# A change to a kernel

A Trainium2 kernel in Tile for eight cores. Each change is traced through the code before it is run; then its result is given, and at the end why.

## The inputs

From the reference program:

~~~python
kernel_name = 'mk_seq_preln_d1_jaxref_r4_e9ffb5'
~~~

The reference program's inputs, by name, type and shape, before any split over the cores:

~~~text
L0_attn_x: bfloat16 [2, 2048, 256]
L0_attn_Wq: bfloat16 [256, 256]
L0_attn_bq: bfloat16 [256]
L0_attn_Wk: bfloat16 [256, 256]
L0_attn_bk: bfloat16 [256]
L0_attn_Wv: bfloat16 [256, 256]
L0_attn_bv: bfloat16 [256]
L0_attn_Wo: bfloat16 [256, 256]
L0_attn_bo: bfloat16 [256]
L0_attn_decay_params: bfloat16 [16, 2]
L0_attn_mix_weights: bfloat16 [16, 2]
L0_ffn_W1: bfloat16 [1024, 256]
L0_ffn_b1: bfloat16 [1024]
L0_ffn_W2: bfloat16 [256, 1024]
L0_ffn_b2: bfloat16 [256]
~~~

## The kernel

This version passes the check below.

~~~python
from concourse import mybir, bass
F = mybir.dt.float32
B = mybir.dt.bfloat16
A = mybir.AluOpType
AF = mybir.ActivationFunctionType
AX = mybir.AxisListType
ET = mybir.EngineType
PSUM = bass.MemoryType.PSUM
SHIFT = 50.0
EPS = 1e-5
def input_shard_spec():
    g = ("core_b", "hbm")
    return {
        "L0_attn_Wq": (g, None), "L0_attn_Wk": (g, None), "L0_attn_Wv": (g, None),
        "L0_attn_bq": (g,), "L0_attn_bk": (g,),
        "L0_attn_decay_params": (g, None), "L0_attn_mix_weights": (g, None),
    }
def kernel(tc, ins, outs):
    nc = tc.nc
    out = outs[0]
    x = ins["L0_attn_x"]
    G = [list(range(8))]
    pools = []
    def pool(**kw):
        p = tc.tile_pool(**kw)
        pools.append(p)
        return p.__enter__()
    cst = pool(name="cst", bufs=1)
    wrk = pool(name="wrk", bufs=2)
    ppool = pool(name="pp", bufs=6)
    spool = pool(name="sps", bufs=2, space=PSUM)
    opool = pool(name="ops", bufs=1, space=PSUM)
    mpool = pool(name="mps", bufs=1, space=PSUM)
    def misc(shape, dt=F, name="m"):
        return mpool.tile(shape, dt, name=name, tag="misc")
    nmm = [0]
    class PE:
        @staticmethod
        def matmul(*a, **k):
            nmm[0] += 1
            return nc.tensor.matmul(*a, **k)
        @staticmethod
        def transpose(*a, **k):
            nmm[0] += 1
            return nc.tensor.transpose(*a, **k)
    pid = nc.sync.partition_id()
    bat = (pid >> 2).with_bounds(min_val=0, max_val=1)
    xb = [cst.tile([128, 4, 256], B, name=f"xb{i}") for i in range(4)]
    xv = x.rearrange("b (n t p) c -> (b n) p t c", n=4, t=4, p=128)
    def load_x(i):
        nc.sync.dma_start(out=xb[i][:], in_=xv[bass.ds(bat * 4 + i, 1)].rearrange("o p t c -> (o p) t c"))
    def vec(name):
        return ins["L0_" + name].rearrange("(o c) -> o c", o=1)
    pf = cst.tile([128, 2, 4, 2], B, name="pf")
    wqkv = cst.tile([64, 3, 256], B, name="wqkv")
    brow = cst.tile([128, 2, 64], B, name="brow")
    load_x(0)
    for k, nm in enumerate(("decay_params", "mix_weights")):
        nc.scalar.dma_start(out=pf[:, k].rearrange("p h n -> p (h n)"),
                            in_=ins["L0_attn_" + nm].rearrange("(o h) n -> o (h n)", o=1).broadcast_to([128, 8]))
    nc.scalar.dma_start(out=wqkv[:, 1, :], in_=ins["L0_attn_Wk"][:, :])
    nc.scalar.dma_start(out=wqkv[:, 0, :], in_=ins["L0_attn_Wq"][:, :])
    nc.scalar.preload_act_table_set("natural_log_exp_and_others")
    nc.gpsimd.dma_start(out=brow[:, 1, :], in_=vec("attn_bk").broadcast_to([128, 64]))
    nc.gpsimd.dma_start(out=brow[:, 0, :], in_=vec("attn_bq").broadcast_to([128, 64]))
    nc.gpsimd.dma_start(out=wqkv[:, 2, :], in_=ins["L0_attn_Wv"][:, :])
    for i in range(1, 4):
        load_x(i)
    wo_ld = cst.tile([128, 2, 256], B, name="wo_ld")
    nc.sync.dma_start(out=wo_ld[:], in_=ins["L0_attn_Wo"].rearrange("(a p) c -> p a c", p=128))
    w1_ld = cst.tile([128, 8, 256], B, name="w1_ld")
    nc.sync.dma_start(out=w1_ld[:], in_=ins["L0_ffn_W1"].rearrange("(a p) c -> p a c", p=128))
    w2_ld = cst.tile([128, 2, 1024], B, name="w2_ld")
    nc.sync.dma_start(out=w2_ld[:], in_=ins["L0_ffn_W2"].rearrange("(a p) c -> p a c", p=128))
    borow = cst.tile([1, 256], B, name="borow")
    bvrow = cst.tile([1, 16, 16], B, name="bvrow")
    b1row = cst.tile([8, 128], B, name="b1row")
    b2row = cst.tile([1, 256], B, name="b2row")
    nc.sync.dma_start(out=borow[:], in_=vec("attn_bo"))
    nc.sync.dma_start(out=bvrow[:].rearrange("p a b -> p (a b)"), in_=vec("attn_bv"))
    nc.sync.dma_start(out=b1row[:], in_=ins["L0_ffn_b1"].rearrange("(k p) -> k p", p=128))
    nc.sync.dma_start(out=b2row[:], in_=vec("ffn_b2"))
    xres = cst.tile([128, 4, 256], B, name="xres")
    for b in range(2):
        nc.sync.dma_start(
            out=xres[64 * b:64 * b + 64],
            in_=x[b].rearrange("(i r t) c -> r t i c", i=4, r=8, t=64)[bass.ds(pid, 1)].rearrange(
                "o t i c -> (o t) i c"))
    ident = cst.tile([128, 128], B, name="ident")
    onesb = cst.tile([128, 512], B, name="onesb")
    epst = cst.tile([128, 1], F, name="epst")
    tio = cst.tile([128, 512], F, name="tio")
    tir = cst.tile([128, 512], F, name="tir")
    dio = cst.tile([128, 128], F, name="dio")
    dab = cst.tile([128, 128], F, name="dab")
    vaug = cst.tile([128, 16, 4, 32], B, name="vaug")
    nc.vector.memset(onesb[:], 1.0)
    nc.vector.memset(epst[:], EPS)
    nc.gpsimd.affine_select(out=ident[:], in_=onesb[:, 0:128], pattern=[[-1, 128]], compare_op=A.is_equal,
                            fill=0.0, base=0, channel_multiplier=1)
    nc.gpsimd.iota(dio[:], pattern=[[1, 128]], base=0, channel_multiplier=-1, allow_small_or_imprecise_dtypes=True)
    nc.gpsimd.iota(tio[:], pattern=[[1, 512]], base=0, channel_multiplier=0, allow_small_or_imprecise_dtypes=True)
    nc.gpsimd.iota(tir[:], pattern=[[-1, 512]], base=512, channel_multiplier=0, allow_small_or_imprecise_dtypes=True)
    nc.vector.memset(vaug[:, :, :, 16:32], 1.0)
    qraw = [cst.tile([128, 512], B, name=f"qraw{i}") for i in range(4)]
    qup = [cst.tile([128, 512], B, name=f"qup{i}") for i in range(4)]
    qdn = [cst.tile([128, 512], B, name=f"qdn{i}") for i in range(4)]
    qdg = [cst.tile([128, 4, 512], B, name=f"qdg{i}") for i in range(4)]
    kraw = [cst.tile([128, 512], B, name=f"kraw{i}") for i in range(4)]
    k1a = [cst.tile([128, 512], B, name=f"k1a{i}") for i in range(4)]
    k1b = [cst.tile([128, 512], B, name=f"k1b{i}") for i in range(4)]
    xnT = [cst.tile([128, 2, 512], B, name=f"xnT{i}") for i in range(4)]
    ka = {}
    kb = {}
    wT = cst.tile([128, 2, 2, 4, 2, 16], B, name="wT")
    wvT = cst.tile([128, 2, 64], B, name="wvT")
    UP = cst.tile([128, 512], B, name="UP")
    DN = cst.tile([128, 512], B, name="DN")
    C = cst.tile([128, 2], F, name="C")
    mask = cst.tile([128, 4, 128], F, name="mask")
    woT = cst.tile([128, 4, 256], B, name="woT")
    w1T = cst.tile([128, 2, 1024], B, name="w1T")
    w2T = cst.tile([128, 8, 256], B, name="w2T")
    xrb = cst.tile([128, 4, 256], F, name="xrb")
    b2b = cst.tile([128, 256], F, name="b2b")
    b1c = cst.tile([128, 8], F, name="b1c")
    lnst = [cst.tile([128, 4, 6], F, name=f"lnst{i}") for i in range(4)]
    lnmv = cst.tile([128, 4, 4, 2], F, name="lnmv")
    lnrs = cst.tile([128, 4, 4], F, name="lnrs")
    xn = [cst.tile([128, 4, 256], B, name=f"xn{i}") for i in range(4)]
    def stats(i):
        for t in range(4):
            nc.vector.bn_stats(lnst[i][:, t, :], xb[i][:, t, :])
        for t in range(4):
            nc.vector.bn_aggr(lnmv[:, i, t, :], lnst[i][:, t, :])
    def rstd(i):
        nc.scalar.activation(lnrs[:, i, :], lnmv[:, i, :, 1], AF.Ln, bias=epst[:])
        nc.scalar.activation(lnrs[:, i, :], lnrs[:, i, :], AF.Exp, scale=-0.5)
    def norm(i):
        for t in range(4):
            nc.vector.tensor_scalar(xn[i][:, t, :], xb[i][:, t, :], lnmv[:, i, t, 0:1], lnrs[:, i, t:t + 1],
                                    A.subtract, A.mult)
    pcol = cst.tile([128, 8], F, name="pcol")
    mix4, qbc, kbc = pcol[:, 4:5], pcol[:, 2:3], pcol[:, 3:4]
    def prep_start():
        V = nc.vector
        pr = cst.tile([128, 2, 4, 2], F, name="pr")
        dpc = cst.tile([128, 4, 2], F, name="dpc")
        mxx = cst.tile([128, 4, 1], F, name="mxx")
        mex = cst.tile([128, 4, 2], F, name="mex")
        eex = cst.tile([128, 4, 2], F, name="eex")
        msum = cst.tile([128, 4, 1], F, name="msum")
        sel8 = cst.tile([128, 8], F, name="sel8")
        sel64 = cst.tile([128, 4, 16], F, name="sel64")
        psel = cst.tile([128, 2, 8], F, name="psel")
        bsel = cst.tile([128, 2, 64], F, name="bsel")
        V.tensor_scalar(dpc[:], pf[:, 0], 0.01, 0.9999, A.max, A.min)
        nc.scalar.activation(pr[:, 0], dpc[:], AF.Ln)
        V.tensor_tensor(mxx[:], pf[:, 1, :, 0:1], pf[:, 1, :, 1:2], A.max)
        V.tensor_tensor(mex[:], pf[:, 1], mxx[:].broadcast_to([128, 4, 2]), A.subtract)
        nc.scalar.activation(eex[:], mex[:], AF.Exp)
        V.tensor_reduce(sel8[:], ident[:].rearrange("p (k d) -> p k d", d=16), AX.X, A.add)
        V.tensor_tensor(msum[:], eex[:, :, 0:1], eex[:, :, 1:2], A.add)
        nc.scalar.activation(msum[:], msum[:], AF.Ln)
        idv = ident[:].rearrange("p (h n d) -> p h n d", h=4, n=2)
        V.tensor_tensor(sel64[:], idv[:, :, 0, :], idv[:, :, 1, :], A.add)
        V.tensor_tensor(pr[:, 1], mex[:], msum[:].broadcast_to([128, 4, 2]), A.subtract)
        prv = pr[:].rearrange("p k h n -> p k (h n)")
        V.tensor_tensor(psel[:], prv, sel8[:].unsqueeze(1).broadcast_to([128, 2, 8]), A.mult)
        V.tensor_reduce(pcol[:, 0:2], psel[:], AX.X, A.add)
        lncol = pcol[:, 0:1]
        nc.scalar.activation(UP[:], tio[:], AF.Exp, scale=lncol)
        V.scalar_tensor_tensor(dab[:], dio[:], -1.0, dio[:], A.mult, A.max)
        stats(0)
        rstd(0)
        nc.scalar.activation(mix4, pcol[:, 1:2], AF.Exp, bias=-1.3862943611198906)
        nc.scalar.activation(DN[:], tir[:], AF.Exp, scale=lncol)
        mk8 = cst.tile([128, 4, 2, 128], F, name="mk8")
        for h in range(2):
            for n in range(2):
                nc.scalar.activation(mk8[:, h, n], dab[:], AF.Exp, scale=pr[:, 0, h, n:n + 1],
                                     bias=pr[:, 1, h, n:n + 1])
        wps = spool.tile([128, 3, 512], F, name="wps", tag="S")
        wpb = wps[:, 0, :].bitcast(B)
        for _ in range(8):
            warm(wps[:, 1, :])
        for i in (1, 0):
            for e in range(2):
                o = (i * 2 + e) * 64
                PE.transpose(wpb[:, o:o + 64], wqkv[:, i, e * 128:e * 128 + 128], ident[0:64, 0:64])
        src = wpb[:, 0:256].rearrange("p (a h d) -> p a h d", a=4, h=4)
        wTv = wT[:].rearrange("p a b h n d -> p (a b) h n d")
        for n in range(2):
            V.tensor_copy(wTv[:, :, :, n, :], src)
        for _ in range(8):
            warm(wps[:, 1, :])
        norm(0)
        ps = spool.tile([128, 3, 512], F, name="ps0", tag="S")
        tp, qp, kp = ps[:, 0, :].bitcast(B), ps[:, 1, :], ps[:, 2, :]
        for t in range(4):
            for e in range(2):
                o = e * 512 + t * 128
                PE.transpose(tp[:, o:o + 128], xn[0][:, t, e * 128:e * 128 + 128], ident[:])
        V.tensor_tensor(bsel[:], brow[:], sel64[:].rearrange("p h d -> p (h d)").unsqueeze(1).broadcast_to(
            [128, 2, 64]), A.mult)
        V.tensor_copy(xnT[0][:, 0, :], tp[:, 0:512])
        nc.scalar.activation(xnT[0][:, 1, :], tp[:, 512:1024], AF.Copy)
        V.tensor_reduce(pcol[:, 2:4], bsel[:], AX.X, A.add)
        for kind, pp in ((1, kp), (0, qp)):
            for e in range(2):
                PE.matmul(pp, lhsT=wT[:, kind, e].rearrange("p h n d -> p (h n d)"),
                                 rhs=xnT[0][:, e, :], start=(e == 0), stop=(e == 1))
        stats(1)
        for h in range(2, 4):
            for n in range(2):
                nc.scalar.activation(mk8[:, h, n], dab[:], AF.Exp, scale=pr[:, 0, h, n:n + 1],
                                     bias=pr[:, 1, h, n:n + 1])
        V.tensor_scalar(kraw[0][:], kp, kbc, mix4, A.add, A.mult)
        nc.scalar.activation(qraw[0][:], qp, AF.Identity, bias=qbc)
        diag_k(0, V)
        for e in range(2):
            o = (4 + e) * 64
            PE.transpose(wpb[:, o:o + 64], wqkv[:, 2, e * 128:e * 128 + 128], ident[0:64, 0:64])
        V.tensor_tensor(mask[:], mk8[:, :, 0, :], mk8[:, :, 1, :], A.add)
        diag_q(0, V)
        V.tensor_copy(wvT[:].rearrange("p a b -> p (a b)"), wpb[:, 256:384])
        rstd(1)
        nc.scalar.activation(C[:, 0:1], lncol, AF.Exp, scale=512.0)
        nc.scalar.activation(C[:, 1:2], lncol, AF.Exp, scale=1024.0)
        norm(1)
    def warm(ps, n=512):
        PE.matmul(ps[:, 0:n], lhsT=onesb[:, 0:128], rhs=onesb[:, 0:n], start=True, stop=True)
    def diag_k(i, eng):
        kv4 = kraw[i][:].rearrange("p (a c) -> p a c", a=4)
        eng.tensor_tensor(k1a[i][:].rearrange("p (a c) -> p a c", a=4), kv4,
                          DN[:, 384:512].unsqueeze(1).broadcast_to([128, 4, 128]), A.mult)
        eng.tensor_tensor(k1b[i][:].rearrange("p (a c) -> p a c", a=4), kv4,
                          UP[:, 0:128].unsqueeze(1).broadcast_to([128, 4, 128]), A.mult)
    def diag_q(i, eng):
        for c in range(4):
            if c < 3:
                eng.tensor_tensor(qdg[i][:, c, 128 * (c + 1):512], qraw[i][:, 128 * (c + 1):512],
                                  UP[:, 0:128 * (3 - c)], A.mult)
            if c > 0:
                eng.tensor_tensor(qdg[i][:, c, 0:128 * c], qraw[i][:, 0:128 * c],
                                  DN[:, 512 - 128 * c:512], A.mult)
    def kver(i, a, m):
        d = ka if a else kb
        if (i, 0) not in d:
            t = cst.tile([128, 512], B, name=f"k{'a' if a else 'b'}{i}_0")
            nc.vector.tensor_tensor(t[:], kraw[i][:], DN[:] if a else UP[:], A.mult)
            d[i, 0] = t
        if (i, m) not in d:
            t = cst.tile([128, 512], B, name=f"k{'a' if a else 'b'}{i}_{m}")
            nc.vector.tensor_scalar(t[:], d[i, 0][:], C[:, m - 1:m], None, A.mult)
            d[i, m] = t
    def vproj(i):
        vp = misc([128, 4, 64], name="vp")
        for t in range(4):
            for e in range(2):
                PE.matmul(vp[:, t, :], lhsT=xnT[i][:, e, t * 128:t * 128 + 128], rhs=wvT[:, e, :],
                                 start=(e == 0), stop=(e == 1))
        return nc.vector.tensor_copy(vaug[:, 4 * i:4 * i + 4, :, 0:16], vp[:].rearrange("p t (h d) -> p t h d", h=4))
    def prep_k(i):
        if i > 1:
            norm(i)
        tp = misc([128, 512], name="tp")[:].bitcast(B)
        for e in range(2):
            for t in range(4):
                o = e * 512 + t * 128
                PE.transpose(tp[:, o:o + 128], xn[i][:, t, e * 128:e * 128 + 128], ident[:])
            if e == 0:
                yield
        nc.vector.tensor_copy(xnT[i][:, 0, :], tp[:, 0:512])
        nc.vector.tensor_copy(xnT[i][:, 1, :], tp[:, 512:1024])
        yield
        pp = misc([128, 512], name="pp")[:]
        for e in range(2):
            PE.matmul(pp, lhsT=wT[:, 1, e].rearrange("p h n d -> p (h n d)"), rhs=xnT[i][:, e, :],
                             start=(e == 0), stop=(e == 1))
            if e == 0:
                yield
        nc.vector.tensor_scalar(kraw[i][:], pp, kbc, mix4, A.add, A.mult)
        kver(i, False, i - 1)
        yield
        late[0] = vproj(i)
        yield
    def prep_q(i):
        pp = misc([128, 512], name="pq")[:]
        for e in range(2):
            PE.matmul(pp, lhsT=wT[:, 0, e].rearrange("p h n d -> p (h n d)"), rhs=xnT[i][:, e, :],
                             start=(e == 0), stop=(e == 1))
            if e == 0:
                yield
        nc.vector.tensor_scalar(qraw[i][:], pp, qbc, None, A.add)
        nc.vector.tensor_tensor(qup[i][:], qraw[i][:], UP[:], A.mult)
        if i < 3:
            nc.vector.tensor_tensor(qdn[i][:], qraw[i][:], DN[:], A.mult)
        diag_k(i, nc.gpsimd)
        diag_q(i, nc.gpsimd)
        for X in range(i):
            kver(X, True, i - X - 1)
        for X in range(i + 1, 4):
            kver(X, False, X - i - 1)
        yield
    quant = {}
    def quantise(nm, w_ld):
        w = w_ld[:].rearrange("p a b -> p (a b)")
        asum = cst.tile([128, 4], F, name="asum" + nm)
        for k in range(4):
            with tc.issue_after(late[0].ins):
                nc.vector.tensor_reduce(asum[:, k:k + 1], w[:, 512 * k:512 * k + 512], AX.X, A.add,
                                        apply_absolute_value=True)
            if k % 2:
                yield
        ahl = cst.tile([128, 2, 4], B, name="ahl" + nm)
        nc.vector.tensor_copy(ahl[:, 0], asum[:])
        nc.vector.tensor_tensor(ahl[:, 1], asum[:], ahl[:, 0], A.subtract)
        yield
        ps = misc([128, 8], name="gps")
        PE.matmul(ps[:], lhsT=onesb[:, 0:128], rhs=ahl[:].rearrange("p a b -> p (a b)"), start=True, stop=True)
        gsum = cst.tile([128, 1], F, name="gsum" + nm)
        nc.vector.tensor_reduce(gsum[:], ps[:], AX.X, A.add)
        thr = cst.tile([128, 2], F, name="thr" + nm)
        nc.vector.tensor_scalar(thr[:, 0:1], gsum[:], 0.5 / 262144.0, 0.5 * EPS, A.mult, A.add)
        nc.vector.tensor_scalar(thr[:, 1:2], thr[:, 0:1], -1.0, None, A.mult)
        neg = wrk.tile([128, 2048], B, name="neg")
        pos = wrk.tile([128, 2048], B, name="pos")
        for k in range(4):
            s = slice(512 * k, 512 * k + 512)
            nc.vector.tensor_scalar(neg[:, s], w[:, s], thr[:, 1:2], None, A.is_lt)
            nc.vector.scalar_tensor_tensor(pos[:, s], w[:, s], thr[:, 0:1], neg[:, s], A.is_gt, A.subtract)
            yield
        quant[nm] = pos
    def prep_wo():
        wop = cst.tile([128, 2, 16, 32], B, name="wop")
        nc.gpsimd.memset(wop[:], 0.0)
        nc.gpsimd.tensor_copy(wop[:, :, :, 0:16], wo_ld[:].rearrange("p a (h d) -> p a h d", h=16))
        bvp = cst.tile([1, 16, 32], B, name="bvp")
        nc.gpsimd.memset(bvp[:], 0.0)
        nc.gpsimd.tensor_copy(bvp[:, :, 0:16], bvrow[:])
        yield
        ps = misc([128, 512], name="wops")[:].bitcast(B)
        for g in range(4):
            for a in range(2):
                o = g * 256 + a * 128
                PE.transpose(ps[:, o:o + 128], wop[:, a, 4 * g:4 * g + 4, :].rearrange("p h d -> p (h d)"),
                                    ident[:])
            if g == 1:
                yield
        nc.vector.tensor_copy(woT[:].rearrange("p a b -> p (a b)"), ps)
        yield
        ps = misc([128, 512], name="bps")[:]
        for g in range(4):
            PE.matmul(ps[:, g:g + 1], lhsT=bvp[:, 4 * g:4 * g + 4, :].rearrange("p h d -> p (h d)"),
                             rhs=onesb[0:1, 0:1], start=True, stop=True)
        PE.matmul(ps[:, 8:16], lhsT=b1row[:], rhs=ident[0:8, 0:8], start=True, stop=True)
        PE.matmul(ps[:, 256:512], lhsT=onesb[0:1, 0:128], rhs=b2row[:], start=True, stop=True)
        bvc = cst.tile([128, 4], B, name="bvc")
        nc.vector.tensor_copy(bvc[:], ps[:, 0:4])
        nc.vector.tensor_copy(b1c[:], ps[:, 8:16])
        nc.vector.tensor_copy(b2b[:], ps[:, 256:512])
        yield
        ps = misc([128, 256], name="bps2")[:]
        PE.matmul(ps, lhsT=onesb[0:1, 0:128], rhs=borow[:], start=True, stop=False)
        for g in range(4):
            PE.matmul(ps, lhsT=bvc[:, g:g + 1].broadcast_to([128, 128]), rhs=woT[:, g, :], start=False,
                             stop=(g == 3))
        bob = cst.tile([128, 256], F, name="bob")
        nc.vector.tensor_copy(bob[:], ps)
        for i in range(4):
            nc.gpsimd.tensor_tensor(xrb[:, i, :], xres[:, i, :], bob[:], A.add)
        yield
    def prep_w1():
        pos = quant["1"]
        for hf in range(2):
            ps = misc([128, 512], name="wtp")[:].bitcast(B)
            for k in range(8):
                PE.transpose(ps[:, k * 128:k * 128 + 128],
                                    pos[:, k * 256 + hf * 128:k * 256 + hf * 128 + 128], ident[:])
                if k == 3:
                    yield
            for k in range(2):
                nc.vector.tensor_copy(w1T[:, hf, 512 * k:512 * k + 512], ps[:, 512 * k:512 * k + 512])
            yield
    def prep_w2():
        pos = quant["2"]
        for hf in range(2):
            ps = misc([128, 512], name="wtp")[:].bitcast(B)
            for k in range(8):
                ft, dh = hf * 4 + k // 2, k % 2
                PE.transpose(ps[:, k * 128:k * 128 + 128],
                                    pos[:, dh * 1024 + ft * 128:dh * 1024 + ft * 128 + 128], ident[:])
                if k == 3:
                    yield
            for k in range(2):
                nc.vector.tensor_copy(w2T[:, hf * 4 + 2 * k:hf * 4 + 2 * k + 2, :].rearrange("p a b -> p (a b)"),
                                      ps[:, 512 * k:512 * k + 512])
            yield
    oT = [cst.tile([128, 16, 32], B, name=f"oT{i}") for i in range(2)]
    for t in oT:
        nc.gpsimd.memset(t[:], 0.0)
    snd = [cst.tile([128, 8, 64], B, name=f"snd{i}") for i in range(4)]
    rcv = [cst.tile([128, 8, 64], B, name=f"rcv{i}") for i in range(4)]
    fin = [cst.tile([128, 256], B, name=f"fin{i}") for i in range(4)]
    gat = [cst.tile([128, 8, 256], B, name=f"gat{i}") for i in range(4)]
    units = [(I, J, h) for I in range(4) for J in range(16) for h in range(4)]
    groups = [units[k:k + 3] for k in range(0, len(units), 3)]
    opsum = {}
    def scores(gi, filled):
        sp = spool.tile([128, 3, 512], F, name="sp", tag="S")
        diag = {}
        if not filled:
            warm(sp[:, 0, :])
        warm(sp[:, 1, :], 256)
        for u, (I, J, h) in enumerate(groups[gi]):
            X, c = J // 4, J % 4
            hs = slice(32 * h, 32 * h + 32)
            cs = slice(128 * c, 128 * c + 128)
            if X < I:
                PE.matmul(sp[:, u, :], lhsT=ka[X, I - X - 1][hs, cs], rhs=qup[I][hs, :], start=True, stop=True)
            elif X > I:
                PE.matmul(sp[:, u, :], lhsT=kb[X, X - I - 1][hs, cs], rhs=qdn[I][hs, :], start=True, stop=True)
            else:
                PE.matmul(sp[:, u, cs], lhsT=kraw[X][hs, cs], rhs=qraw[I][hs, cs], start=True, stop=True)
                if c < 3:
                    PE.matmul(sp[:, u, 128 * (c + 1):512], lhsT=k1a[X][hs, cs],
                                     rhs=qdg[I][hs, c, 128 * (c + 1):512], start=True, stop=True)
                if c > 0:
                    PE.matmul(sp[:, u, 0:128 * c], lhsT=k1b[X][hs, cs],
                                     rhs=qdg[I][hs, c, 0:128 * c], start=True, stop=True)
                diag.setdefault(c, []).append((u, h))
        with tc.high_priority():
            for c, lst in diag.items():
                u0, h0 = lst[0]
                n = len(lst)
                v = sp[:, u0:u0 + n, 128 * c:128 * c + 128]
                nc.vector.tensor_tensor(v, v, mask[:, h0:h0 + n, :], A.mult)
        return sp
    def expo(gi, sp):
        n = len(groups[gi])
        p = ppool.tile([128, 3, 512], B, name="p")
        nc.scalar.activation(p[:, 0:n, :], sp[:, 0:n, :], AF.Exp, bias=-SHIFT)
        return p
    def pv(batch):
        for (I, J, h), p, u in batch:
            if (J, h) == (0, 0):
                opsum[I] = opool.tile([128, 512], F, name="ops")
            PE.matmul(opsum[I][32 * h:32 * h + 32, :], lhsT=vaug[:, J, h, :], rhs=p[:, u, :],
                             start=(J == 0), stop=(J == 15), skip_group_check=True)
            if (J, h) == (15, 3):
                finish_attn(I)
    def finish_attn(I):
        with tc.high_priority():
            t1 = wrk.tile([128, 16, 32], F, name="t1")
            nc.vector.transpose(t1[:].rearrange("p a b -> p (a b)"), opsum[I][:])
            rl = wrk.tile([128, 16], F, name="rl")
            nc.vector.reciprocal(rl[:], t1[:, :, 16])
            nc.vector.tensor_tensor(oT[I % 2][:, :, 0:16], t1[:, :, 0:16],
                                    rl[:].unsqueeze(2).broadcast_to([128, 16, 16]), A.mult)
            nc.vector.transpose(snd[I][:].rearrange("p a b -> p (a b)"),
                                oT[I % 2][:].rearrange("p a b -> p (a b)"))
            inc = cc.remote_dma_broadcast_einops(rcv[I][:], snd[I][:], remote_sem=cc.sems[I],
                                                 rearrange="R p S f -> S p R f")
            cc.wait_inc(cc.sems[I], inc, acquire=[rcv[I][:]])
    def ffn(I):
        last = I == 3
        if last:
            sa = spool.tile([128, 3, 512], F, name="fa", tag="S")
            sb_ = spool.tile([128, 3, 512], F, name="fb", tag="S")
        yp = sa[:, 0, 0:256] if last else misc([128, 256], name="yp")[:]
        for g in range(4):
            for b in range(2):
                pr = slice(64 * b, 64 * b + 64)
                PE.matmul(yp[pr, :], lhsT=rcv[I][:, 4 * b + g, :], rhs=woT[:, g, :], start=(g == 0),
                                 stop=(g == 3), skip_group_check=True)
            if g == 1:
                yield
        x1 = wrk.tile([128, 256], F, name="x1")
        nc.vector.tensor_tensor(x1[:], yp, xrb[:, I, :], A.add)
        st = wrk.tile([128, 6], F, name="st2")
        mv = wrk.tile([128, 2], F, name="mv2")
        rs = wrk.tile([128, 1], F, name="rs2")
        nc.vector.bn_stats(st[:], x1[:])
        nc.vector.bn_aggr(mv[:], st[:])
        x1b = wrk.tile([128, 256], F, name="x1b")
        nc.gpsimd.tensor_tensor(x1b[:], x1[:], b2b[:], A.add)
        yield
        yield
        nc.scalar.activation(rs[:], mv[:, 1:2], AF.Ln, bias=epst[:])
        nc.scalar.activation(rs[:], rs[:], AF.Exp, scale=-0.5)
        z = wrk.tile([128, 256], B, name="z")
        nc.vector.tensor_scalar(z[:], x1[:], mv[:, 0:1], rs[:], A.subtract, A.mult)
        yield
        zp = (sa[:, 1, :] if last else misc([128, 512], name="zp")[:]).bitcast(B)
        for e in range(2):
            PE.transpose(zp[:, e * 128:e * 128 + 128], z[:, e * 128:e * 128 + 128], ident[:])
        zT = wrk.tile([128, 2, 128], B, name="zT")
        nc.vector.tensor_copy(zT[:].rearrange("p a b -> p (a b)"), zp[:, 0:256])
        yield
        hT = wrk.tile([128, 8, 128], B, name="hT")
        for hf in range(2):
            hp = (sa[:, 2, :], sb_[:, 0, :])[hf] if last else misc([128, 512], name="hp")[:]
            for k in range(4):
                ft = hf * 4 + k
                o = hp[:, k * 128:k * 128 + 128]
                for e in range(2):
                    PE.matmul(o, lhsT=w1T[:, e, ft * 128:ft * 128 + 128], rhs=zT[:, e, :], start=(e == 0),
                                     stop=(e == 1))
                if k == 1:
                    yield
            for k in range(4):
                ft = hf * 4 + k
                o = hp[:, k * 128:k * 128 + 128]
                if last and k % 2:
                    nc.scalar.activation(hT[:, ft, :], o, AF.Relu, bias=b1c[:, ft:ft + 1])
                else:
                    nc.vector.tensor_scalar(hT[:, ft, :], o, b1c[:, ft:ft + 1], 0.0, A.add, A.max)
            yield
        o2 = sb_[:, 1, 0:256] if last else misc([128, 256], name="o2")[:]
        for ft in range(8):
            PE.matmul(o2, lhsT=hT[:, ft, :], rhs=w2T[:, ft, :], start=(ft == 0), stop=(ft == 7))
            if ft in (1, 3, 5):
                yield
        nc.vector.tensor_tensor(fin[I][:], o2, x1b[:], A.add)
        inc = cc.remote_dma_broadcast_einops(gat[I][:], fin[I][:], remote_sem=cc.sems[4 + I],
                                             repeat="R p f -> S p R f")
        cc.wait_inc(cc.sems[4 + I], inc, acquire=[gat[I][:]])
        for b in range(2):
            (nc.sync if b == 0 or not last else nc.scalar).dma_start(
                out=out[b, 512 * I:512 * I + 512, :].rearrange("(r t) c -> t r c", r=8),
                in_=gat[I][64 * b:64 * b + 64])
        yield
    with tc.collective(replica_groups=G, shared_outs=[t[:] for t in rcv + gat], sems=8) as cc, \
            tc.manual_schedule(engines={ET.PE, ET.Activation}):
        with tc.manual_schedule(engines={ET.DVE}):
            prep_start()
            stats(2)
            stats(3)
        nc.vector.tensor_tensor(qdn[0][:], qraw[0][:], DN[:], A.mult)
        late = [None]
        fill = []
        def chain():
            vproj(0)
            yield
            for g in ([prep_k(1), prep_k(2), prep_k(3), prep_q(1), prep_wo(), quantise("1", w1_ld), quantise("2", w2_ld),
                       prep_q(2), prep_w1(), prep_w2(), prep_q(3)]):
                yield from g
        bg = chain()
        done = {"bg": False}
        filled = [False]
        def step():
            filled[0] = False
            if not done["bg"]:
                try:
                    n0 = nmm[0]
                    next(bg)
                    filled[0] = nmm[0] > n0
                    return
                except StopIteration:
                    done["bg"] = True
            while ready:
                try:
                    n0 = nmm[0]
                    next(ready[0])
                    filled[0] = nmm[0] > n0
                    return
                except StopIteration:
                    ready.pop(0)
        ready = []
        pvq = []
        waiting = []
        ng = len(groups)
        fin_step = {}
        for gi in range(ng):
            sp = scores(gi, filled[0])
            p = expo(gi, sp)
            if gi == 1:
                rstd(2)
            if gi == 2:
                rstd(3)
            waiting.append((gi, [(u, p, k) for k, u in enumerate(groups[gi])]))
            while waiting and waiting[0][0] <= gi - 2:
                pvq.extend(waiting.pop(0)[1])
            if len(pvq) >= 4:
                b, pvq = pvq[:4], pvq[4:]
                pv(b)
                for (I, J, h), _, _ in b:
                    if (J, h) == (15, 3):
                        fin_step[I] = gi
            for I, s in list(fin_step.items()):
                if gi >= s + 4:
                    ready.append(ffn(I))
                    del fin_step[I]
            step()
            if gi in (1, 3):
                step()
        for _, l in waiting:
            pvq.extend(l)
        while pvq:
            b, pvq = pvq[:4], pvq[4:]
            pv(b)
        for g in ready:
            for _ in g:
                pass
        for _ in ffn(3):
            pass
    for p in reversed(pools):
        p.__exit__(None, None, None)
~~~

## The check

Each version is built for the chip and then run in the instruction-level simulator with its race detector on. The run must end, and the outputs must be finite and agree with the reference within bounds. A version can fail by a data race, a semaphore race, a deadlock, NaN or inf, wrong values, a read of memory that it has not written, or a refusal by the build. The simulator fills memory that was never written with NaN and refuses most reads of bytes that still belong to an earlier tile. Tile gives a tile its slot at its first write; tiles of one tag take their slots in the order in which the code first writes them, while other ready work may be reordered; a deadlock over slots is found when the kernel is built. The race detector takes semaphore waits and drains, with what follows from them, as order. Queue order serves between TensorE's matmuls and transposes, except in the row-tile case below; on another engine it does not order a compute instruction's write after an earlier compute instruction's read, whatever the distance. It also counts as data races, when nothing orders them, two engines on one PSUM bank and 32-partition quadrant, reads included; two matmuls from different row tiles of one tiling mode into one bank and quadrant; and two Pool instructions in which different Q7 cores both read or both write the same 16 partitions, the cores being counted from each operand's start partition. A wait on an engine's compute instruction covers its earlier compute instructions. Most reads of SBUF or PSUM bytes last written under another tensor's name are refused, padding included.

## Change 1, to the kernel above

~~~diff
--- before.py
+++ after.py
@@ -128,18 +128,22 @@
     lnmv = cst.tile([128, 4, 4, 2], F, name="lnmv")
     lnrs = cst.tile([128, 4, 4], F, name="lnrs")
     xn = [cst.tile([128, 4, 256], B, name=f"xn{i}") for i in range(4)]
+    def bn(i, ts):
+        for t in ts:
+            nc.vector.bn_stats(lnst[i][:, t, :], xb[i][:, t, :])
+    def aggr(i, ts):
+        for t in ts:
+            nc.vector.bn_aggr(lnmv[:, i, t, :], lnst[i][:, t, :])
     def stats(i):
-        for t in range(4):
-            nc.vector.bn_stats(lnst[i][:, t, :], xb[i][:, t, :])
-        for t in range(4):
-            nc.vector.bn_aggr(lnmv[:, i, t, :], lnst[i][:, t, :])
-    def rstd(i):
-        nc.scalar.activation(lnrs[:, i, :], lnmv[:, i, :, 1], AF.Ln, bias=epst[:])
-        nc.scalar.activation(lnrs[:, i, :], lnrs[:, i, :], AF.Exp, scale=-0.5)
-    def norm(i):
-        for t in range(4):
-            nc.vector.tensor_scalar(xn[i][:, t, :], xb[i][:, t, :], lnmv[:, i, t, 0:1], lnrs[:, i, t:t + 1],
-                                    A.subtract, A.mult)
+        bn(i, range(4))
+        aggr(i, range(4))
+    def rstd(i, lo=0, hi=4):
+        nc.scalar.activation(lnrs[:, i, lo:hi], lnmv[:, i, lo:hi, 1], AF.Ln, bias=epst[:])
+        nc.scalar.activation(lnrs[:, i, lo:hi], lnrs[:, i, lo:hi], AF.Exp, scale=-0.5)
+    def norm(i, ts=range(4), eng=None):
+        for t in ts:
+            (eng or nc.vector).tensor_scalar(xn[i][:, t, :], xb[i][:, t, :], lnmv[:, i, t, 0:1],
+                                             lnrs[:, i, t:t + 1], A.subtract, A.mult)
     pcol = cst.tile([128, 8], F, name="pcol")
     mix4, qbc, kbc = pcol[:, 4:5], pcol[:, 2:3], pcol[:, 3:4]
     def prep_start():
@@ -171,73 +175,88 @@
         lncol = pcol[:, 0:1]
         nc.scalar.activation(UP[:], tio[:], AF.Exp, scale=lncol)
         V.scalar_tensor_tensor(dab[:], dio[:], -1.0, dio[:], A.mult, A.max)
-        stats(0)
-        rstd(0)
-        nc.scalar.activation(mix4, pcol[:, 1:2], AF.Exp, bias=-1.3862943611198906)
-        nc.scalar.activation(DN[:], tir[:], AF.Exp, scale=lncol)
         mk8 = cst.tile([128, 4, 2, 128], F, name="mk8")
-        for h in range(2):
-            for n in range(2):
-                nc.scalar.activation(mk8[:, h, n], dab[:], AF.Exp, scale=pr[:, 0, h, n:n + 1],
-                                     bias=pr[:, 1, h, n:n + 1])
+        prk = [pr[:, k, 0:3].unsqueeze(3).broadcast_to([128, 3, 2, 128]) for k in range(2)]
+        nc.gpsimd.tensor_tensor(mk8[:, 0:3], dab[:].unsqueeze(1).unsqueeze(1).broadcast_to([128, 3, 2, 128]), prk[0],
+                                A.mult)
+        nc.gpsimd.tensor_tensor(mk8[:, 0:3], mk8[:, 0:3], prk[1], A.add)
+        wm = opool.tile([128, 512], F, name="wm", tag="ops")
         wps = spool.tile([128, 3, 512], F, name="wps", tag="S")
         wpb = wps[:, 0, :].bitcast(B)
         for _ in range(8):
-            warm(wps[:, 1, :])
-        for i in (1, 0):
+            warm(wm)
+        for i in (1, 0, 2):
             for e in range(2):
                 o = (i * 2 + e) * 64
                 PE.transpose(wpb[:, o:o + 64], wqkv[:, i, e * 128:e * 128 + 128], ident[0:64, 0:64])
+        for _ in range(5):
+            warm(wm)
+        bn(0, (0, 1))
+        aggr(0, (0, 1))
+        rstd(0, 0, 2)
+        bn(0, (2, 3))
+        aggr(0, (2, 3))
+        nc.scalar.activation(DN[:], tir[:], AF.Exp, scale=lncol)
+        rstd(0, 2, 4)
+        nc.scalar.activation(mix4, pcol[:, 1:2], AF.Exp, bias=-1.3862943611198906)
         src = wpb[:, 0:256].rearrange("p (a h d) -> p a h d", a=4, h=4)
         wTv = wT[:].rearrange("p a b h n d -> p (a b) h n d")
         for n in range(2):
             V.tensor_copy(wTv[:, :, :, n, :], src)
-        for _ in range(8):
-            warm(wps[:, 1, :])
         norm(0)
         ps = spool.tile([128, 3, 512], F, name="ps0", tag="S")
-        tp, qp, kp = ps[:, 0, :].bitcast(B), ps[:, 1, :], ps[:, 2, :]
+        tp, kp = ps[:, 0, :].bitcast(B), ps[:, 2, :]
+        tq = wps[:, 2, :].bitcast(B)
+        qp = misc([128, 512], name="qp")[:]
         for t in range(4):
-            for e in range(2):
-                o = e * 512 + t * 128
-                PE.transpose(tp[:, o:o + 128], xn[0][:, t, e * 128:e * 128 + 128], ident[:])
+            for e, d in ((0, tp), (1, tq)):
+                PE.transpose(d[:, t * 128:t * 128 + 128], xn[0][:, t, e * 128:e * 128 + 128], ident[:])
         V.tensor_tensor(bsel[:], brow[:], sel64[:].rearrange("p h d -> p (h d)").unsqueeze(1).broadcast_to(
             [128, 2, 64]), A.mult)
         V.tensor_copy(xnT[0][:, 0, :], tp[:, 0:512])
-        nc.scalar.activation(xnT[0][:, 1, :], tp[:, 512:1024], AF.Copy)
+        nc.scalar.activation(xnT[0][:, 1, :], tq[:, 0:512], AF.Copy)
         V.tensor_reduce(pcol[:, 2:4], bsel[:], AX.X, A.add)
+        V.tensor_copy(wvT[:].rearrange("p a b -> p (a b)"), wpb[:, 256:384])
         for kind, pp in ((1, kp), (0, qp)):
             for e in range(2):
                 PE.matmul(pp, lhsT=wT[:, kind, e].rearrange("p h n d -> p (h n d)"),
-                                 rhs=xnT[0][:, e, :], start=(e == 0), stop=(e == 1))
-        stats(1)
-        for h in range(2, 4):
-            for n in range(2):
-                nc.scalar.activation(mk8[:, h, n], dab[:], AF.Exp, scale=pr[:, 0, h, n:n + 1],
-                                     bias=pr[:, 1, h, n:n + 1])
+                          rhs=xnT[0][:, e, :], start=(e == 0), stop=(e == 1))
+        nc.scalar.activation(mk8[:, 0:3], mk8[:, 0:3], AF.Exp)
+        for n in range(2):
+            nc.scalar.activation(mk8[:, 3, n], dab[:], AF.Exp, scale=pr[:, 0, 3, n:n + 1],
+                                 bias=pr[:, 1, 3, n:n + 1])
+        bn(1, (0, 1))
+        V.tensor_tensor(mask[:, 0:3], mk8[:, 0:3, 0, :], mk8[:, 0:3, 1, :], A.add)
         V.tensor_scalar(kraw[0][:], kp, kbc, mix4, A.add, A.mult)
         nc.scalar.activation(qraw[0][:], qp, AF.Identity, bias=qbc)
-        diag_k(0, V)
-        for e in range(2):
-            o = (4 + e) * 64
-            PE.transpose(wpb[:, o:o + 64], wqkv[:, 2, e * 128:e * 128 + 128], ident[0:64, 0:64])
-        V.tensor_tensor(mask[:], mk8[:, :, 0, :], mk8[:, :, 1, :], A.add)
-        diag_q(0, V)
-        V.tensor_copy(wvT[:].rearrange("p a b -> p (a b)"), wpb[:, 256:384])
-        rstd(1)
-        nc.scalar.activation(C[:, 0:1], lncol, AF.Exp, scale=512.0)
-        nc.scalar.activation(C[:, 1:2], lncol, AF.Exp, scale=1024.0)
-        norm(1)
+        diag_k(0, V, (0,))
+        diag_q(0, V, (0,))
+        bn(1, (2, 3))
+        def pre1():
+            diag_k(0, V, (1,))
+            diag_q(0, V, (1,))
+            V.tensor_tensor(mask[:, 3:4], mk8[:, 3:4, 0, :], mk8[:, 3:4, 1, :], A.add)
+        def pre2():
+            diag_q(0, V, (2,))
+        def pre3():
+            diag_q(0, V, (3,))
+        def pre4():
+            V.tensor_tensor(qdn[0][:], qraw[0][:], DN[:], A.mult)
+            nc.scalar.activation(C[:, 0:1], lncol, AF.Exp, scale=512.0)
+            nc.scalar.activation(C[:, 1:2], lncol, AF.Exp, scale=1024.0)
+        return {1: pre1, 2: pre2, 3: pre3, 4: pre4}
     def warm(ps, n=512):
         PE.matmul(ps[:, 0:n], lhsT=onesb[:, 0:128], rhs=onesb[:, 0:n], start=True, stop=True)
-    def diag_k(i, eng):
+    def diag_k(i, eng, which=(0, 1)):
         kv4 = kraw[i][:].rearrange("p (a c) -> p a c", a=4)
-        eng.tensor_tensor(k1a[i][:].rearrange("p (a c) -> p a c", a=4), kv4,
-                          DN[:, 384:512].unsqueeze(1).broadcast_to([128, 4, 128]), A.mult)
-        eng.tensor_tensor(k1b[i][:].rearrange("p (a c) -> p a c", a=4), kv4,
-                          UP[:, 0:128].unsqueeze(1).broadcast_to([128, 4, 128]), A.mult)
-    def diag_q(i, eng):
-        for c in range(4):
+        if 0 in which:
+            eng.tensor_tensor(k1a[i][:].rearrange("p (a c) -> p a c", a=4), kv4,
+                              DN[:, 384:512].unsqueeze(1).broadcast_to([128, 4, 128]), A.mult)
+        if 1 in which:
+            eng.tensor_tensor(k1b[i][:].rearrange("p (a c) -> p a c", a=4), kv4,
+                              UP[:, 0:128].unsqueeze(1).broadcast_to([128, 4, 128]), A.mult)
+    def diag_q(i, eng, cs=range(4)):
+        for c in cs:
             if c < 3:
                 eng.tensor_tensor(qdg[i][:, c, 128 * (c + 1):512], qraw[i][:, 128 * (c + 1):512],
                                   UP[:, 0:128 * (3 - c)], A.mult)
@@ -263,7 +282,8 @@
         return nc.vector.tensor_copy(vaug[:, 4 * i:4 * i + 4, :, 0:16], vp[:].rearrange("p t (h d) -> p t h d", h=4))
     def prep_k(i):
         if i > 1:
-            norm(i)
+            norm(i, (0, 1))
+            norm(i, (2, 3), nc.gpsimd)
         tp = misc([128, 512], name="tp")[:].bitcast(B)
         for e in range(2):
             for t in range(4):
@@ -466,9 +486,8 @@
     def ffn(I):
         last = I == 3
         if last:
-            sa = spool.tile([128, 3, 512], F, name="fa", tag="S")
-            sb_ = spool.tile([128, 3, 512], F, name="fb", tag="S")
-        yp = sa[:, 0, 0:256] if last else misc([128, 256], name="yp")[:]
+            tb = [tpool.tile([128, 512], F, name=f"tb{k}") for k in range(6)]
+        yp = tb[0][:, 0:256] if last else misc([128, 256], name="yp")[:]
         for g in range(4):
             for b in range(2):
                 pr = slice(64 * b, 64 * b + 64)
@@ -492,15 +511,15 @@
         z = wrk.tile([128, 256], B, name="z")
         nc.vector.tensor_scalar(z[:], x1[:], mv[:, 0:1], rs[:], A.subtract, A.mult)
         yield
-        zp = (sa[:, 1, :] if last else misc([128, 512], name="zp")[:]).bitcast(B)
+        zp = (tb[1][:] if last else misc([128, 512], name="zp")[:]).bitcast(B)
         for e in range(2):
             PE.transpose(zp[:, e * 128:e * 128 + 128], z[:, e * 128:e * 128 + 128], ident[:])
         zT = wrk.tile([128, 2, 128], B, name="zT")
         nc.vector.tensor_copy(zT[:].rearrange("p a b -> p (a b)"), zp[:, 0:256])
         yield
-        hT = wrk.tile([128, 8, 128], B, name="hT")
+        hTs = [wrk.tile([128, 4, 128], B, name=f"hT{k}") for k in range(2)]
         for hf in range(2):
-            hp = (sa[:, 2, :], sb_[:, 0, :])[hf] if last else misc([128, 512], name="hp")[:]
+            hp = tb[2 + hf][:] if last else misc([128, 512], name="hp")[:]
             for k in range(4):
                 ft = hf * 4 + k
                 o = hp[:, k * 128:k * 128 + 128]
@@ -512,14 +531,14 @@
             for k in range(4):
                 ft = hf * 4 + k
                 o = hp[:, k * 128:k * 128 + 128]
-                if last and k % 2:
-                    nc.scalar.activation(hT[:, ft, :], o, AF.Relu, bias=b1c[:, ft:ft + 1])
+                if last and hf:
+                    nc.scalar.activation(hTs[hf][:, k, :], o, AF.Relu, bias=b1c[:, ft:ft + 1])
                 else:
-                    nc.vector.tensor_scalar(hT[:, ft, :], o, b1c[:, ft:ft + 1], 0.0, A.add, A.max)
+                    nc.vector.tensor_scalar(hTs[hf][:, k, :], o, b1c[:, ft:ft + 1], 0.0, A.add, A.max)
             yield
-        o2 = sb_[:, 1, 0:256] if last else misc([128, 256], name="o2")[:]
+        o2 = tb[4][:, 0:256] if last else misc([128, 256], name="o2")[:]
         for ft in range(8):
-            PE.matmul(o2, lhsT=hT[:, ft, :], rhs=w2T[:, ft, :], start=(ft == 0), stop=(ft == 7))
+            PE.matmul(o2, lhsT=hTs[ft // 4][:, ft % 4, :], rhs=w2T[:, ft, :], start=(ft == 0), stop=(ft == 7))
             if ft in (1, 3, 5):
                 yield
         nc.vector.tensor_tensor(fin[I][:], o2, x1b[:], A.add)
@@ -533,13 +552,10 @@
         yield
     with tc.collective(replica_groups=G, shared_outs=[t[:] for t in rcv + gat], sems=8) as cc, \
             tc.manual_schedule(engines={ET.PE, ET.Activation}):
-        with tc.manual_schedule(engines={ET.DVE}):
-            prep_start()
-            stats(2)
-            stats(3)
-        nc.vector.tensor_tensor(qdn[0][:], qraw[0][:], DN[:], A.mult)
+        dv = tc.manual_schedule(engines={ET.DVE})
+        dv.__enter__()
+        pre = prep_start()
         late = [None]
-        fill = []
         def chain():
             vproj(0)
             yield
@@ -573,12 +589,23 @@
         ng = len(groups)
         fin_step = {}
         for gi in range(ng):
+            if gi in pre:
+                pre[gi]()
+            if gi == 4:
+                dv.__exit__(None, None, None)
+                stats(2)
+                rstd(2)
+            if gi == 8:
+                stats(3)
+                rstd(3)
             sp = scores(gi, filled[0])
             p = expo(gi, sp)
+            if gi == 0:
+                aggr(1, range(4))
+                rstd(1)
             if gi == 1:
-                rstd(2)
-            if gi == 2:
-                rstd(3)
+                norm(1, (0, 1))
+                norm(1, (2, 3), nc.gpsimd)
             waiting.append((gi, [(u, p, k) for k, u in enumerate(groups[gi])]))
             while waiting and waiting[0][0] <= gi - 2:
                 pvq.extend(waiting.pop(0)[1])
@@ -593,7 +620,7 @@
                     ready.append(ffn(I))
                     del fin_step[I]
             step()
-            if gi in (1, 3):
+            if gi in (2, 3):
                 step()
         for _, l in waiting:
             pvq.extend(l)
@@ -603,6 +630,9 @@
         for g in ready:
             for _ in g:
                 pass
+        for _ in range(3):
+            pools.pop().__exit__(None, None, None)
+        tpool = pool(name="tps", bufs=1, space=PSUM)
         for _ in ffn(3):
             pass
     for p in reversed(pools):
~~~

### Trace

1. The diff in order. Statistics: `stats` splits into `bn`/`aggr`, `rstd` takes `lo, hi`, and `norm` takes tile indices and an engine. `prep_start`: `mk8` for heads 0 to 2 is built on Pool and exponentiated in place. Warm matmuls go to a new PSUM tile `wm` (tag "ops"). The three weight transposes come first. `tq` uses bank 2 of `wps`, and `qp` moves to a "misc" tile. Diagonal work is split, with parts deferred to `pre1`..`pre3`; `pre4` holds `qdn[0]` and `C`. `diag_k`/`diag_q` take subsets. `prep_k` norms half on Pool. `ffn(3)` uses six tiles from a new pool `tps`, and `hT` becomes `hT0`/`hT1`. The driver keeps the DVE manual schedule open to gi 4, moves the statistics and steps, and pops three pools before `ffn(3)`.

2. Statistics helpers. `lnmv[:, i, lo:hi, 1]` and `lnrs[:, i, lo:hi]` are both [128, 2] for (0,2) and (2,4). For i=0, `bn(0,(0,1))` and `aggr(0,(0,1))` precede `rstd(0,0,2)`. The second half does the same before `rstd(0,2,4)`, and `norm(0)` follows both. All four columns are written before they are read.

3. Pool arithmetic for `mk8`. `pr[:, k, 0:3].unsqueeze(3)` is [128,3,2,1], broadcast to [128,3,2,128]. `dab` with two unsqueezes is [128,1,1,128], broadcast to the same. `mk8[:, 0:3]` is [128,3,2,128]. The value is dab*pr0+pr1, then `AF.Exp`, which equals the old exp with scale and bias. Are the operands legal? They are float32 SBUF with three free dims at most, and all start at partition 0. Pool may not touch PSUM, and none of these is PSUM. The second op reads what the first wrote on the same Pool cores' partitions, and Tile tracks the dependency. `pr[:, 1]` is written by the `mex`/`msum` subtract earlier in the text, and `dab` just above. Head 3 still comes from ACT into `mk8[:, 3, n]`.

4. PSUM tags at the start. `sps` holds 2 x 3 banks, `ops` 1 and `mps` 1, which is 8. Does `wm` add a bank? Its tag is "ops", and `opsum[I]` is made with `name="ops"` and no tag. Tiles such as `xb{i}` in a one-buffer pool live together under distinct names, so the name serves as the tag, and the two share one slot. `wm` is first written in `prep_start` and its last access is the fifth later warm. `opsum[0]` is first written by `pv` at gi 3, after it on the same PE order. No reader of `wm` exists, so stale data there does not matter, and `start=True` with J=0 resets the accumulation.

5. `wps` and `ps0`. Weight transposes use offsets (i*2+e)*64: q at 0..127, k at 128..255, v at 256..383. `src` reads 0:256 and `wvT` reads 256:384, both after the transposes and each in the layout the old code had. `wqkv[:, 2]` arrives by the Pool DMA and Tile makes the PE wait on it. `tp` is bank 0 of `ps0`, `tq` bank 2 of `wps`, `kp` bank 2 of `ps0`, and `qp` the misc bank. Each gets writes and reads ordered by bank tracking within its tensor. Could two open accumulation groups share a bank? `kp` and `qp` lie in separate banks, so no clear by one `start=True` reaches the other. Both S slots are free once `wvT`, the xnT copies and `kraw` are done, all textually before scores(0).

6. First groups and the deferred pieces. gi 0 holds (0,0,0..2): it needs `k1a[0]`, `qdg[0]` c=0 and mask heads 0..2. `diag_k(0, V, (0,))`, `diag_q(0, V, (0,))` and `mask[:, 0:3]` write them. gi 1 holds (0,0,3),(0,1,0),(0,1,1): it needs mask head 3, `k1b` and c=1, which `pre1` writes before `scores(1)`. gi 2 reaches J=2, covered by `pre2`. gi 4 starts at unit 12, J=3, covered by `pre3` at gi 3. gi 5 has unit 16, J=4, and needs `qdn[0]` and `kb[1,0]`; `pre4` at gi 4 writes `qdn[0]`. Every region is written in time.

7. Does the moved `step` leave `kb[1,0]` late? Steps: gi 0 runs `vproj(0)`; gi 1 runs prep_k(1) part 1; gi 2 runs parts 2 and 3; gi 3 runs parts 4 and 5. Part 4 calls `kver(1, False, 0)` at gi 3, ahead of gi 5. The total by gi 3 is six, the same as the old 1+2+1+2.

8. `norm(1)` comes at gi 1 after `expo`, before that iteration's `step()`, whose transposes read `xn[1]`. `aggr(1)` and `rstd(1)` are at gi 0, and both halves of `bn(1)` are in `prep_start`. prep_k(2) starts at gi 4, where `stats(2)`/`rstd(2)` were traced at the top. It takes gi 4 to 8, so prep_k(3) starts at gi 9, after gi 8's `stats(3)`/`rstd(3)`. `C` is written at gi 4 and first used by `kver(2, False, 1)` at gi 7.

9. Pool `tensor_scalar` in `norm`: bf16 in and out, two float32 [128,1] scalars of one dtype, all SBUF, all from partition 0. It writes t=2,3 while VectorE writes t=0,1, which are separate bytes. Whether this Pool form has any further restriction, the Trainium skill does not say; it describes Pool as capable of ordinary elementwise work.

10. Can the longer DVE manual schedule deadlock? PE, ACT and DVE then follow the text. Each slot reuse waits only on textually earlier accessors: misc `qp` is read by the qraw activation before `vproj(0)`, and `sp` at gi+2 waits for `expo(gi)`. Text order therefore completes, and the free Pool work depends only on earlier text. `dv.__exit__` at gi 4 closes with no inner context open.

11. The tail. Pools were opened in the order cst, wrk, pp, sps, ops, mps, so three pops close mps, ops and sps in stack order. Does anything still use them? pvq is drained, including `finish_attn(3)`, and `step()` and `for g in ready` between them finish ffn 0 to 2. `fin_step[3]` is never set in the loop, since unit 255 reaches `pv` only after it, so ffn(3) is not in `ready`. Six `tb` tiles take six of eight banks. `tb5` is never written, as `qup[0]` never is, and it needs no slot. New tiles over old banks wait for the old releases, and each is first written by a `start=True` matmul or a transpose.

12. `ffn(3)` reads: `tb[2]` goes to VectorE only, `tb[3]` to ACT only, and `tb[4]` holds o2. `hTs[ft // 4][:, ft % 4]` matches the writes at [hf][k]. `hT0` and `hT1` at 1024 bytes each replace 2048, so space is unchanged. `tpool` is bound before `ffn(3)` first runs.

13. Weighing: no fault was found. The riskiest new access is the `tb` tiles over banks just left by `sps`, `ops` and `mps`, closed by the drain loops before `pools.pop()` and the pool releases. Next is `qdg`/`mask` in parts, closed by `pre[gi]()` ahead of `scores`. The forecast is a pass; the remaining doubt lies in builder checks on the Pool operands and the mid-kernel pool exit.

Verdict before the run: it passes the check (chance of passing: 85 in 100).

### Result

The version passed the check.

## Why change 1 passed

A near version read memory that it had not written, or went out of bounds:

~~~text
concourse.bass_interp.WorkerFailure: Worker process crashed during simulation: 1 (exit code 1), 2 (exit code 1), 3 (exit code 1), 4 (exit code 1), 5 (exit code 1), 6 (exit code 1), 7 (exit code 1), 8 (exit code 1)
Worker 1 raised RuntimeError: Attempt to read data for sbuf tensor lnmv_213 (id: 75) accessed memory that's uninitialized
(The other workers' errors are in this exception's `raised`, and on stderr.)
~~~

From that version to this one:

~~~diff
--- before.py
+++ after.py
@@ -234,11 +234,8 @@
         bn(1, (2, 3))
         def pre1():
-            aggr(1, range(4))
             diag_k(0, V, (1,))
             diag_q(0, V, (1,))
             V.tensor_tensor(mask[:, 3:4], mk8[:, 3:4, 0, :], mk8[:, 3:4, 1, :], A.add)
         def pre2():
-            norm(1, (0, 1))
-            norm(1, (2, 3), nc.gpsimd)
             diag_q(0, V, (2,))
         def pre3():
@@ -605,5 +602,9 @@
             p = expo(gi, sp)
             if gi == 0:
+                aggr(1, range(4))
                 rstd(1)
+            if gi == 1:
+                norm(1, (0, 1))
+                norm(1, (2, 3), nc.gpsimd)
             waiting.append((gi, [(u, p, k) for k, u in enumerate(groups[gi])]))
             while waiting and waiting[0][0] <= gi - 2:
~~~

The easiest break is the order of the statistics of token block 1 (`xb[1]`), whose `aggr`, `rstd` and `norm` moved out of `prep_start` into the loop. `rstd(1)` reads `lnmv[:, 1, :, 1]`, and a read traced before its producer has nothing to depend on. Here gi 0 has `aggr(1, range(4))` directly above `rstd(1)`, after both `bn(1, ...)` calls in `prep_start`.

The near version kept `rstd(1)` at gi 0 but put `aggr(1, range(4))` in `pre1`, which runs at gi 1. So the Ln activation read `lnmv` before any write to those columns, and the message names exactly that tensor.

It also held `norm(1, ...)` in `pre2` at gi 2. `step()` at gi 1 already runs the first part of `prep_k(1)`, which transposes `xn[1]`; so `xn[1]` too was read before its write in the order traced. The passing version norms at gi 1, before `step()`.

The rule, from the check's text and the message: memory must be written before it is read. Tile orders accesses to the same memory in the order the code traces them and cannot supply a later producer.

The remaining deferred writes also precede their readers: `pre[gi]()` stands above `scores(gi, filled[0])`.

On a chip. No chip run of this version is shown, and a pass in the simulator leaves that open.

The trace in hindsight. The forecast was right. Step 8 decided it: it places `aggr(1)` and `rstd(1)` at gi 0 and `norm(1)` before the gi 1 `step()`, the very lines that separate the near version. Recounted: `vproj(0)` plus five parts of `prep_k(1)` make six steps by gi 3; `prep_k(2)` runs gi 4 to 8; `prep_k(3)` starts at gi 9; the first `pv` is at gi 3. Step 4's "the name serves as the tag" was an inference about the builder; step 9 and the pool exit in step 11 were left as doubts. The build and run accept the shared slot, the Pool `tensor_scalar` and the early pops in the simulator.

To carry over. When a prologue is cut into pieces run at chosen loop trips, list for each piece the trip and the place within the trip of its producer and its first reader, including readers inside a generator's `step()`.
